# Rescheduling the per-batch copy, projection and placement steps inside the token loop, and adding dummy matmuls on TensorE around the last projection and before the expert tiles

A Trainium2 kernel in raw Bass, reviewed for correctness before it was run.

## The reference

~~~python
import numpy as np
import jax
import jax.numpy as jnp
def _softmax(x, axis=-1):
    return jax.nn.softmax(x, axis=axis)
def _gelu(x):
    return jax.nn.gelu(x, approximate=True)
def _silu(x):
    return jax.nn.silu(x)
def _sigmoid(x):
    return jax.nn.sigmoid(x)
def _layernorm(x, axis=-1, eps=1e-05):
    m = jnp.mean(x, axis=axis, keepdims=True)
    v = jnp.var(x, axis=axis, keepdims=True)
    return (x - m) / jnp.sqrt(v + eps)
def _scatter_add(tgt, idx, src, axis=0):
    return tgt.at[idx].add(src)
def _segment_sum(src, seg, n):
    return jax.ops.segment_sum(src, seg, n)
kernel_name = 'mk_vit_tower_postln_d1_tok_img768_r4_7d75a7'
def setup_inputs(seed: int=0):
    np.random.seed(seed)
    _w = jnp.asarray
    def _rec_inputs():
        import jax
        import jax.numpy as jnp
        _rk = jax.random.key(seed)
        x = 7.57192e-06 + 1.00007 * jax.random.normal(jax.random.fold_in(_rk, 1), (64, 3, 224, 224), jnp.float32)
        return x
    x = _rec_inputs()
    def _L0_tok_setup():
        import jax, jax.numpy as jnp
        import numpy as np
        IMAGE_SIZE = 224
        NUM_CHANNELS = 3
        NUM_BINS = 16
        EMBED_DIM = 192
        FILTER_SIZE = 96
        CROP = 2 * FILTER_SIZE
        BIN_SIZE = CROP * CROP // NUM_BINS
        IN_FEATURES = NUM_CHANNELS * BIN_SIZE
        SEQ_LEN = NUM_BINS + 1
        def _sorted_radial_indices(H, W):
            y, x = np.meshgrid(np.arange(H), np.arange(W), indexing='ij')
            d = np.sqrt((x - W / 2.0) ** 2 + (y - H / 2.0) ** 2).reshape(-1)
            return jnp.asarray(np.argsort(d, kind='stable'))
        def _sinusoidal_pe(seq_len, d):
            pos = np.arange(seq_len)[:, None].astype(np.float32)
            div = np.exp(np.arange(0, d, 2).astype(np.float32) * (-np.log(10000.0) / d))
            pe = np.zeros((seq_len, d), dtype=np.float32)
            pe[:, 0::2] = np.sin(pos * div)
            pe[:, 1::2] = np.cos(pos * div)
            return jnp.asarray(pe)
        key = jax.random.key(seed)
        k1, k2, k3 = jax.random.split(key, 3)
        images = jax.random.normal(k1, (64, NUM_CHANNELS, IMAGE_SIZE, IMAGE_SIZE), dtype=jnp.float32)
        cls_token = jax.random.normal(k2, (1, 1, EMBED_DIM), dtype=jnp.float32)
        W = jax.random.normal(k3, (EMBED_DIM, IN_FEATURES), dtype=jnp.float32) * 0.02
        b = jnp.zeros((EMBED_DIM,), dtype=jnp.float32)
        return {'images': images, 'cls_token': cls_token, 'W': W, 'b': b}
    _L0_tok_all = _L0_tok_setup()
    _L0_tok_in = {k: v for k, v in _L0_tok_all.items() if k in ('cls_token', 'W', 'b')}
    del _L0_tok_all
    def _L0_attn_setup():
        import jax, jax.numpy as jnp
        import numpy as np
        B, S, D, H = (8, 256, 192, 12)
        HS = D // H
        key = jax.random.key(seed)
        k1, k2, k3 = jax.random.split(key, 3)
        x = jax.random.normal(k1, (B, S, D), dtype=jnp.float32)
        W_attn = jax.random.normal(k2, (D, 3 * H * HS), dtype=jnp.float32) * 0.02
        b_attn = jnp.zeros((3 * H * HS,), dtype=jnp.float32)
        W_proj = jax.random.normal(k3, (H * HS, D), dtype=jnp.float32) * 0.02
        b_proj = jnp.zeros((D,), dtype=jnp.float32)
        return {'x': x, 'W_attn': W_attn, 'b_attn': b_attn, 'W_proj': W_proj, 'b_proj': b_proj}
    _L0_attn_all = _L0_attn_setup()
    _L0_attn_in = {k: v for k, v in _L0_attn_all.items() if k in ('W_attn', 'b_attn', 'W_proj', 'b_proj')}
    del _L0_attn_all
    def _L0_ffn_setup():
        import jax, jax.numpy as jnp
        import numpy as np
        B, N, DIM, HEADS = (4, 256, 192, 12)
        HIDDEN, E, TOPK = (768, 8, 2)
        EPS = 1e-05
        def _layernorm(x, g, b):
            mu = jnp.mean(x, axis=-1, keepdims=True)
            var = jnp.var(x, axis=-1, keepdims=True)
            return (x - mu) * jax.lax.rsqrt(var + EPS) * g + b
        key = jax.random.key(seed)
        ks = jax.random.split(key, 10)
        s = 0.02
        return {'x': jax.random.normal(ks[0], (B, N, DIM), dtype=jnp.float32), 'ln1_g': jnp.ones((DIM,), jnp.float32), 'ln1_b': jnp.zeros((DIM,), jnp.float32), 'qkv_w': jax.random.normal(ks[1], (3 * DIM, DIM), jnp.float32) * s, 'proj_w': jax.random.normal(ks[2], (DIM, DIM), jnp.float32) * s, 'proj_b': jnp.zeros((DIM,), jnp.float32), 'ln2_g': jnp.ones((DIM,), jnp.float32), 'ln2_b': jnp.zeros((DIM,), jnp.float32), 'gate_w': jax.random.normal(ks[3], (E, DIM), jnp.float32) * s, 'gate_b': jnp.zeros((E,), jnp.float32), 'w1': jax.random.normal(ks[4], (E, HIDDEN, DIM), jnp.float32) * s, 'b1': jnp.zeros((E, HIDDEN), jnp.float32), 'w2': jax.random.normal(ks[5], (E, DIM, HIDDEN), jnp.float32) * s, 'b2': jnp.zeros((E, DIM), jnp.float32)}
    _L0_ffn_all = _L0_ffn_setup()
    _L0_ffn_in = {k: v for k, v in _L0_ffn_all.items() if k in ('ln1_g', 'ln1_b', 'qkv_w', 'proj_w', 'proj_b', 'ln2_g', 'ln2_b', 'gate_w', 'gate_b', 'w1', 'b1', 'w2', 'b2')}
    del _L0_ffn_all
    return {'x': x, 'L0_tok_cls_token': _L0_tok_in['cls_token'], 'L0_tok_W': _L0_tok_in['W'], 'L0_tok_b': _L0_tok_in['b'], 'L0_attn_W_attn': _L0_attn_in['W_attn'], 'L0_attn_b_attn': _L0_attn_in['b_attn'], 'L0_attn_W_proj': _L0_attn_in['W_proj'], 'L0_attn_b_proj': _L0_attn_in['b_proj'], 'L0_ffn_ln1_g': _L0_ffn_in['ln1_g'], 'L0_ffn_ln1_b': _L0_ffn_in['ln1_b'], 'L0_ffn_qkv_w': _L0_ffn_in['qkv_w'], 'L0_ffn_proj_w': _L0_ffn_in['proj_w'], 'L0_ffn_proj_b': _L0_ffn_in['proj_b'], 'L0_ffn_ln2_g': _L0_ffn_in['ln2_g'], 'L0_ffn_ln2_b': _L0_ffn_in['ln2_b'], 'L0_ffn_gate_w': _L0_ffn_in['gate_w'], 'L0_ffn_gate_b': _L0_ffn_in['gate_b'], 'L0_ffn_w1': _L0_ffn_in['w1'], 'L0_ffn_b1': _L0_ffn_in['b1'], 'L0_ffn_w2': _L0_ffn_in['w2'], 'L0_ffn_b2': _L0_ffn_in['b2']}
def reference(x, L0_tok_cls_token, L0_tok_W, L0_tok_b, L0_attn_W_attn, L0_attn_b_attn, L0_attn_W_proj, L0_attn_b_proj, L0_ffn_ln1_g, L0_ffn_ln1_b, L0_ffn_qkv_w, L0_ffn_proj_w, L0_ffn_proj_b, L0_ffn_ln2_g, L0_ffn_ln2_b, L0_ffn_gate_w, L0_ffn_gate_b, L0_ffn_w1, L0_ffn_b1, L0_ffn_w2, L0_ffn_b2):
    import jax
    import jax.numpy as jnp
    def _L0_tok_ref(images, cls_token, W, b):
        import jax, jax.numpy as jnp
        import numpy as np
        IMAGE_SIZE = 224
        NUM_CHANNELS = 3
        NUM_BINS = 16
        EMBED_DIM = 192
        FILTER_SIZE = 96
        CROP = 2 * FILTER_SIZE
        BIN_SIZE = CROP * CROP // NUM_BINS
        IN_FEATURES = NUM_CHANNELS * BIN_SIZE
        SEQ_LEN = NUM_BINS + 1
        def _sorted_radial_indices(H, W):
            y, x = np.meshgrid(np.arange(H), np.arange(W), indexing='ij')
            d = np.sqrt((x - W / 2.0) ** 2 + (y - H / 2.0) ** 2).reshape(-1)
            return jnp.asarray(np.argsort(d, kind='stable'))
        def _sinusoidal_pe(seq_len, d):
            pos = np.arange(seq_len)[:, None].astype(np.float32)
            div = np.exp(np.arange(0, d, 2).astype(np.float32) * (-np.log(10000.0) / d))
            pe = np.zeros((seq_len, d), dtype=np.float32)
            pe[:, 0::2] = np.sin(pos * div)
            pe[:, 1::2] = np.cos(pos * div)
            return jnp.asarray(pe)
        B, C, H, Wd = images.shape
        f = jnp.fft.fftshift(jnp.fft.fft2(images))
        y, x = jnp.meshgrid(jnp.arange(H), jnp.arange(Wd), indexing='ij')
        mask = (jnp.abs(x - Wd // 2) <= FILTER_SIZE) & (jnp.abs(y - H // 2) <= FILTER_SIZE)
        f = f * mask.astype(f.dtype)
        cy, cx = (H // 2, Wd // 2)
        f = f[:, :, cy - FILTER_SIZE:cy + FILTER_SIZE, cx - FILTER_SIZE:cx + FILTER_SIZE]
        power = jnp.abs(f).astype(jnp.float32)
        idx = _sorted_radial_indices(CROP, CROP)
        power_sorted = power.reshape(B, C, CROP * CROP)[:, :, idx]
        ps = power_sorted.reshape(B, C, NUM_BINS, BIN_SIZE)
        tokens = ps.transpose(0, 2, 1, 3).reshape(B, NUM_BINS, C * BIN_SIZE)
        tokens = jnp.einsum('bnf,ef->bne', tokens, W) + b
        cls = jnp.broadcast_to(cls_token, (B, 1, EMBED_DIM))
        tokens = jnp.concatenate([cls, tokens], axis=1)
        tokens = tokens + _sinusoidal_pe(SEQ_LEN, EMBED_DIM)[None]
        return tokens
    def _L0_attn_ref(x, W_attn, b_attn, W_proj, b_proj):
        import jax, jax.numpy as jnp
        import numpy as np
        B, S, D, H = (8, 256, 192, 12)
        HS = D // H
        b, s, d = x.shape
        qkv = (x @ W_attn + b_attn).reshape(b, s, 3, H, HS)
        q, k, v = (qkv[:, :, 0], qkv[:, :, 1], qkv[:, :, 2])
        scale = jnp.sqrt(jnp.asarray(HS, dtype=x.dtype))
        scores = jnp.einsum('bqhd,bkhd->bhqk', q, k) / scale
        causal = jnp.tril(jnp.ones((s, s), dtype=bool))
        scores = jnp.where(causal, scores, -jnp.inf)
        attn = jax.nn.softmax(scores, axis=-1)
        out = jnp.einsum('bhqk,bkhd->bqhd', attn, v).reshape(b, s, H * HS)
        return out @ W_proj + b_proj
    def _L0_ffn_ref(x, ln1_g, ln1_b, qkv_w, proj_w, proj_b, ln2_g, ln2_b, gate_w, gate_b, w1, b1, w2, b2):
        import jax, jax.numpy as jnp
        import numpy as np
        B, N, DIM, HEADS = (4, 256, 192, 12)
        HIDDEN, E, TOPK = (768, 8, 2)
        EPS = 1e-05
        def _layernorm(x, g, b):
            mu = jnp.mean(x, axis=-1, keepdims=True)
            var = jnp.var(x, axis=-1, keepdims=True)
            return (x - mu) * jax.lax.rsqrt(var + EPS) * g + b
        b, n, d = x.shape
        hd = d // HEADS
        scale = hd ** (-0.5)
        h = _layernorm(x, ln1_g, ln1_b)
        qkv = h @ qkv_w.T
        qkv = qkv.reshape(b, n, 3, HEADS, hd).transpose(2, 0, 3, 1, 4)
        q, k, v = (qkv[0], qkv[1], qkv[2])
        attn = jax.nn.softmax(jnp.einsum('bhnd,bhmd->bhnm', q, k) * scale, axis=-1)
        a = jnp.einsum('bhnm,bhmd->bhnd', attn, v)
        a = a.transpose(0, 2, 1, 3).reshape(b, n, d)
        a = a @ proj_w.T + proj_b
        x = x + a
        h2 = _layernorm(x, ln2_g, ln2_b)
        t = h2.reshape(-1, d)
        T = t.shape[0]
        logits = t @ gate_w.T + gate_b
        top_val, top_idx = jax.lax.top_k(logits, TOPK)
        score = jax.nn.softmax(top_val, axis=-1)
        cw = jnp.zeros((T, E), t.dtype).at[jnp.arange(T)[:, None], top_idx].add(score)
        out = jnp.zeros_like(t)
        for e in range(E):
            he = jax.nn.gelu(t @ w1[e].T + b1[e], approximate=False)
            ye = he @ w2[e].T + b2[e]
            out = out + cw[:, e:e + 1] * ye
        return x + out.reshape(b, n, d)
    h = _L0_tok_ref(x, L0_tok_cls_token, L0_tok_W, L0_tok_b)
    h = _layernorm(h + _L0_attn_ref(h, L0_attn_W_attn, L0_attn_b_attn, L0_attn_W_proj, L0_attn_b_proj), axis=-1)
    h = _layernorm(h + _L0_ffn_ref(h, L0_ffn_ln1_g, L0_ffn_ln1_b, L0_ffn_qkv_w, L0_ffn_proj_w, L0_ffn_proj_b, L0_ffn_ln2_g, L0_ffn_ln2_b, L0_ffn_gate_w, L0_ffn_gate_b, L0_ffn_w1, L0_ffn_b1, L0_ffn_w2, L0_ffn_b2), axis=-1)
    return h
_drawn_inputs = setup_inputs
def setup_inputs(seed=0):
    import zlib
    import numpy as np
    out = dict(_drawn_inputs(seed))
    spreads = {'L0_tok_b': (0.0, 0.8),
     'L0_attn_b_attn': (0.0, 0.8),
     'L0_attn_b_proj': (0.0, 0.377),
     'L0_ffn_ln1_g': (1.0, 0.6),
     'L0_ffn_ln1_b': (0.0, 0.8),
     'L0_ffn_proj_b': (0.0, 0.1),
     'L0_ffn_ln2_g': (1.0, 0.6),
     'L0_ffn_ln2_b': (0.0, 0.745),
     'L0_ffn_gate_b': (0.0, 0.341),
     'L0_ffn_b1': (0.0, 0.754),
     'L0_ffn_b2': (0.0, 0.1)}
    factors = {}
    for name, (base, spread) in spreads.items():
        noise = np.random.default_rng([zlib.crc32(name.encode()), seed]).standard_normal(out[name].shape)
        drawn = base * np.exp(spread * noise) if base else spread * noise
        out[name] = jnp.asarray(drawn.astype(out[name].dtype))
    for name, factor in factors.items():
        out[name] = (out[name] * factor).astype(out[name].dtype)
    return out
~~~

## The kernel before

This version passed the check below.

Parts that the change does not touch are left out, as marked.

~~~python
from contextlib import ExitStack
import numpy as np
import concourse.bass as bass
from concourse import mybir
F32 = mybir.dt.float32
I32 = mybir.dt.int32
ALU = mybir.AluOpType
ACT = mybir.ActivationFunctionType
AX_X = mybir.AxisListType.X
P = 128
BATCH, CHANNELS, SIDE = 64, 3, 224
IMGS = BATCH * CHANNELS
HALF = SIDE // 2
CROP = 192
FREQ = CROP // 2 + 1
PAIR = 2 * FREQ
BINS = 16
BIN = CROP * CROP // BINS
CHUNKS = BIN // 2 // P
DIM = 192
SEQ = BINS + 1
RECORDS = FREQ * FREQ
RECORD = CHANNELS * 2 * BATCH
PATCHES = 4
PLAIN = 5
ROWS = RECORDS + PATCHES * P
EPS = 1e-5
TOKENS = BATCH * SEQ
HEADS, HEAD = 12, 16
KH = DIM // 2
HPH = HEADS // 2
UI = 8
UT = UI * SEQ
AUNITS = BATCH // UI
LANES = 4
LANE = P // LANES
HS = HPH * SEQ
SCALE = HEAD ** -0.5
EXPERTS, HIDDEN, TOPK = 8, 768, 2
HT = HIDDEN // P
REST = DIM - P
W1_COLS = HIDDEN + HIDDEN // 2 + HT
TT = -(-TOKENS // P)
TPAD = TT * P
TC = 3 * P
NC = TT // 3
MT = TOKENS * TOPK // P + EXPERTS - 1
SHARE_T = TT - 1
TAIL = TOKENS - SHARE_T * P
def constants():
# ... lines 51 to 94 left out
    return {"dft": dft, "rank_row": np.ascontiguousarray(rank_row), "swaps": swaps, "rank": rank, "causal": causal, "spread": spread, "own_v": own_v, "identity": np.eye(P, dtype=np.float32),
# ... lines 96 to 100 left out
            "iota": np.tile(np.arange(MT, dtype=np.float32), (P, 1)),
            "multiples": np.tile(P * np.arange(TT, dtype=np.float32), (P, 1)),
            "not_past": np.tile((e[None, :] <= e[:, None]).astype(np.float32), (P, 1, 1))}
# ... lines 104 to 116 left out
G_IMGS = 4
GROUPS = IMGS // G_IMGS
UNITS = IMGS // 2
PASSES = 3
PASS_GROUPS = GROUPS // PASSES
PASS_ENDS = [PASS_GROUPS * (p + 1) for p in range(PASSES)]
R_BUFS = 2
R_GROUPS = R_BUFS * PASS_GROUPS
UPG = G_IMGS // 2
PIECES = 8
PIECE = FREQ // PIECES
STORES = 16 * (PIECES + 2)
Y_RING, FOLD_RING, A_RING, UV_RING, SS_RING = 4, 2, 4, 2, 2
BODY_G = 4
BODY_U = BODY_G * UPG
S2_LAG = 2
SQ_LAG = 2
def spectrum(nc, ctx, sem, xh, table, dft_in, power, w_tok, wt, wt_in, load_constants):
    sb = lambda name, shape, dt=F32: ctx.enter_context(nc.sbuf_tensor(name, shape, dt))
    R = power[0:FREQ].rearrange("p u (k s b) -> p u k s b", s=2, b=BATCH)
# ... lines 137 to 144 left out
    ps1 = ctx.enter_context(nc.psum_tensor("ps1", [P, 2, 2, 512], F32))
    ps2 = ctx.enter_context(nc.psum_tensor("ps2", [P, 2, 2, 512], F32))
# ... lines 147 to 161 left out
    def program_sync(sp):
# ... lines 163 to 176 left out
        AHEAD = 2 * BODY_G
# ... lines 178 to 205 left out
    def program_pool(pool):
# ... lines 207 to 223 left out
        SUM_LAG = 3
        pipeline(pool, step, BODY_G, [(BODY_G, GROUPS, BODY_G)], GROUPS + SUM_LAG)
    def program_tensor(pe):
        pe.wait_ge(dft_in_s, 16)
        def first_dft(u, j):
# ... lines 229 to 232 left out
            for i in range(2):
                for chunk in range(2):
                    for part in range(2):
                        x0 = ((j % UPG) * 2 + i) * SIDE + chunk * HALF
                        col = chunk * PAIR + part * FREQ
                        last = pe.matmul(ps1[0:HALF, j % 2, i, col:col + FREQ],
                                         fold[:, j // UPG % FOLD_RING, part, x0:x0 + HALF],
                                         dft[:, part * FREQ:(part + 1) * FREQ], start=True, stop=True)
            last.then_inc(dft1_done, 1)
        def second_dft(u, j):
            pe.wait_ge(folded_done, u + 1)
            at_least(pe, uv_done, u - 1)
            src = folded[:, j % A_RING]
            pe.matmul(ps2[0:FREQ, j % 2, 0, 0:2 * PAIR], dft[:, 0:FREQ], src[:, 0], start=True, stop=True)
            out = ps2[0:FREQ, j % 2, 1, 0:2 * PAIR].rearrange("p (i c) -> p i c", i=2)
            for part in range(2):
                last = pe.matmul(out[:, :, part * FREQ:(part + 1) * FREQ], dft[:, FREQ:PAIR],
                                 src[:, 1, :, (1 - part) * FREQ:(2 - part) * FREQ], start=True, stop=True)
            last.then_inc(dft2_done, 1)
        def step(t, j):
# ... lines 253 to 257 left out
    def program_scalar(act):
# ... lines 259 to 278 left out
        ODD = S2_LAG
        SQ = ODD + SQ_LAG
        RT = SQ + 3
        def step(t, j):
# ... lines 283 to 287 left out
            if dyn or SQ <= t < UNITS + SQ:
                square(t - SQ, j - SQ)
            if (j - RT) % UPG == 0 and (dyn or t >= RT):
                root((t - RT) // UPG, (j - RT) // UPG)
        pipeline(act, step, BODY_U, [(BODY_U, UNITS, BODY_U)], UNITS + RT)
    def program_vector(dve):
# ... lines 294 to 314 left out
        ODD = S2_LAG
        def step(t, j):
            if j % UPG == 0 and (not isinstance(t, int) or t + UPG < UNITS):
                fold_odd(t // UPG + 1, j // UPG + 1)
            if not isinstance(t, int) or t < UNITS:
# ... lines 320 to 325 left out
def tokens_of_rings(nc, ctx, sem, rank_row, swaps, index_in, a, table, raw, wt, wt_in, x_all, spare, W, xT, spectrum_done):
    ps = W["psum"]
    sb = lambda name, shape, dt=F32: ctx.enter_context(nc.sbuf_tensor(name, shape, dt))
    RING, SCALED, SWAPPED = 6, 3, 3
# ... lines 330 to 346 left out
    gathered = [sem(f"gathered{i}") for i in range(RING)]
    ends_in = [sem(f"ends_in{i}") for i in range(PATCHES)]
    patch_stored = [sem(f"patch_stored{i}") for i in range(2)]
    ends_scaled_done, patch_done = sem("ends_scaled_done"), sem("patch_done")
    scaled_done, points_done, points_used, tok_out = (
        sem("scaled_done"), sem("points_done"), sem("points_used"), sem("tok_out"))
    tok_stored = sem("tok_stored")
    adds_in, adds_set, cls_set, cls_stored = sem("adds_in"), sem("adds_set"), sem("cls_set"), sem("cls_stored")
    turned, batch_set, batch_mm = sem("turned"), sem("batch_set"), sem("batch_mm")
    q_out, k_out = W["q_out"], W["k_out"]
    PAIRS = BINS // 2
    STEPS = PAIRS * CHUNKS
    PATCH_AT = 2
    def by_pairs(eng, step):
        def pair(q, jq):
            for chunk in range(CHUNKS):
                step(q * CHUNKS + chunk, jq * CHUNKS + chunk, q)
        pipeline(eng, pair, 2, [(2, PAIRS, 2)], PAIRS)
    FINISH_AT, TURN_AT, COPY_AT, PROJECT_AT, K_AT, Q_AT, CLS_TURN_AT = 2, 3, 0, 1, 4, 7, 4
    def program_sync(sp):
        spectrum_done(sp)
        for dst, src in ((ring_pos[:, :, :], a["ring_pos"]), (b_tok[:, :], a["b_tok"].to_broadcast([P, DIM])),
                         (cls[:, :], a["cls"].to_broadcast([BATCH, DIM])),
                         (cls_pos[:, :], a["cls_pos"].to_broadcast([BATCH, DIM]))):
            sp.dma_start(dst, src).then_inc(adds_in, 16)
        for t in range(PATCHES):
            sp.wait_ge(patch_done, 2 * (t + 1))
            sp.dma_start(table[RECORDS + t * P:RECORDS + (t + 1) * P, :],
                         patch[:, t % 2].rearrange("p c s b -> p (c s b)")).then_inc(patch_stored[t % 2], 16)
        ones = a["all_ones"].rearrange("(h p) n -> h (p n)", h=2)[:, 0:xT.shape[2]]
        sp.dma_start(xT[KH:KH + 1], ones[None, :, :]).then_inc(W["pads_set"], 16)
        sp.wait_ge(cls_set, 2)
        sp.dma_start(raw.rearrange("(b s) e -> b s e", s=SEQ)[:, 0, :], cls[:, :]).then_inc(cls_stored, 16)
    def store_tokens(sp):
        sp.wait_ge(tok_out, PAIRS)
        by_half = raw.rearrange("(b s) e -> b s e", s=SEQ)[:, 1:SEQ, :].rearrange("b (q h) e -> h b q e", h=2)
        for half in range(2):
            sp.dma_start(by_half[half], tok[half * BATCH:(half + 1) * BATCH, :, :]).then_inc(tok_stored, 16)
    def program_pool(pool):
# ... lines 386 to 407 left out
        for n in range(STEPS):
            step(n, n)
    def by_position(buf, first, count):
        return buf[0:KH, :, 0:TOKENS].rearrange("p h (b s) -> p h s b", s=SEQ)[:, :, bass.ds(first, count), :]
    def lanes_at(first, count):
        return xT[0:KH].rearrange("p h (b s) -> p h s b", s=LANE)[:, :, bass.ds(first, count), :]
    def program_tensor(pe):
        pe.wait_ge(wt_in, 16 * CHANNELS)
        def turn(b, j):
            if isinstance(b, int) and b == 0:
                pe.wait_ge(W["in"], W["in_n"])
                pe.wait_ge(cls_set, 2)
# ... lines 420 to 424 left out
            for h in range(2):
                last = pe.transpose(ps[0:KH, 2, h * P:h * P + rows_of], source[:, h * KH:(h + 1) * KH],
                                    W["identity"][0:rows_of, 0:rows_of])
            last.then_inc(turned, 1)
        def project(b, j):
            pe.wait_ge(batch_set, b + 1)
            at_least(pe, q_out, b)
            at_least(pe, k_out, 2 * b)
            n = BATCH if isinstance(b, int) and b == 0 else P
            for t in range(4):
                for h in range(2):
                    last = pe.matmul(ps[0:KH, 3 + t // 2, t % 2 * P:t % 2 * P + n], W["wqk"][0:KH + h, h, t * KH:(t + 1) * KH],
                                     batchT[0:KH + h, j % 2, h, 0:n], start=(h == 0), stop=(h == 1))
            last.then_inc(batch_mm, 1)
        def step(n, j, pair):
            q, chunk = j // CHUNKS, j % CHUNKS
            if q == 0 and chunk == CLS_TURN_AT:
                turn(0, 0)
            if q >= 1 and chunk == TURN_AT:
                turn(pair, q)
            if q >= 1 and chunk == PROJECT_AT:
                project(pair - 1, q - 1)
            if chunk == 0:
                at_least(pe, tok_out, pair - 1)
            pe.wait_ge(points_done, n + 1)
            for c in range(CHANNELS):
                for s in range(2):
                    last = pe.matmul(ps[:, q % 2, 0:DIM],
                                     points[:, j % SWAPPED, c, s].rearrange("p h b -> p (h b)"), wt[:, c, s, chunk, :],
                                     start=(chunk == 0 and c == 0 and s == 0),
                                     stop=(chunk == CHUNKS - 1 and c == CHANNELS - 1 and s == 1))
            last.then_inc(points_used, 1)
        for n in range(STEPS):
            step(n, n, n // CHUNKS)
        project(PAIRS - 1, PAIRS - 1)
        turn(PAIRS, PAIRS)
        project(PAIRS, PAIRS)
    def program_scalar(act):
        def batch_copies(b, j):
            if isinstance(b, int) and b == 0:
                act.wait_ge(W["in"], W["in_n"])
            cls_batch = isinstance(b, int) and b == 0
            first, count = (0, 1) if cls_batch else (2 * b - 1, 2)
            n = count * BATCH
            act.wait_ge(turned, b + 1)
            part = ps[0:KH, 2, 0:2 * P].rearrange("p (h n) -> p h n", h=2)[:, :, 0:n]
            act.activation(lanes_at(first, count), part.rearrange("p h (s b) -> p h s b", b=BATCH), ACT.Copy)
            at_least(act, batch_mm, b)
            act.activation(batchT[0:KH, j % 2, :, 0:n], part, ACT.Copy).then_inc(batch_set, 1)
        def batch_q(b, j):
            cls_batch = isinstance(b, int) and b == 0
            first, count = (0, 1) if cls_batch else (2 * b - 1, 2)
            n = count * BATCH
            act.wait_ge(batch_mm, b + 1)
            part = ps[0:KH, 3, 0:2 * P].rearrange("p (h n) -> p h n", h=2)[:, :, 0:n]
            act.activation(by_position(q_all, first, count), part.rearrange("p h (s b) -> p h s b", b=BATCH), ACT.Copy
                           ).then_inc(q_out, 1)
        def scale_ends(t):
            act.wait_ge(ends_in[t], 32)
            at_least(act, patch_done, 2 * (t - 1))
            for e in range(2):
                act.activation(ends_scaled[:, t % 2, e, :].rearrange("p (c b) -> p c b", c=CHANNELS),
                               ends(t)[:, e, :].rearrange("p (c s b) -> p c s b", c=CHANNELS, s=2)[:, :, 1, :],
                               ACT.Identity, scale=swaps[:, 0, 2 * STEPS + 2 * t + e, None]).then_inc(ends_scaled_done, 1)
        def step(n, j, pair):
            if isinstance(n, int) and j == PATCH_AT:
                for t in range(PATCHES):
                    scale_ends(t)
            act.wait_ge(gathered[j % RING], n // RING * 32 + 32)
            at_least(act, points_done, n - SCALED + 1)
            for half in range(2):
                last = act.activation(scaled[:, j % SCALED, half, :].rearrange("p (c s b) -> p c s b", c=CHANNELS, s=2),
                                      rows[:, j % RING, half, :].rearrange("p (c s b) -> p c s b", c=CHANNELS, s=2
                                                                           )[:, :, ::-1, :], ACT.Identity,
                                      scale=swaps[:, 0, bass.ds(2 * n + half, 1)])
            last.then_inc(scaled_done, 1)
            q, chunk = j // CHUNKS, j % CHUNKS
            if q >= 1 and chunk == COPY_AT:
                batch_copies(pair - 1, q - 1)
            if q >= 1 and chunk == Q_AT:
                batch_q(pair - 1, q - 1)
        act.wait_ge(index_in, 32)
        by_pairs(act, step)
        batch_copies(PAIRS - 1, PAIRS - 1)
        batch_q(PAIRS - 1, PAIRS - 1)
        batch_copies(PAIRS, PAIRS)
        batch_q(PAIRS, PAIRS)
    def program_vector(dve):
        dve.memset(batchT[KH:KH + 1, :, 1, :], 1.0).then_inc(cls_set, 1)
        dve.wait_ge(index_in, 32)
        dve.wait_ge(W["in"], W["in_n"])
        dve.wait_ge(adds_in, 64)
        dve.tensor_tensor(cls[:, :], cls[:, :], cls_pos[:, :], ALU.add).then_inc(cls_set, 1)
        dve.tensor_tensor(ring_pos[:, :, :], ring_pos[:, :, :], b_tok[:, None, :].to_broadcast([P, BINS // 2, DIM]),
                          ALU.add).then_inc(adds_set, 1)
        dve.wait_ge(adds_set, 1)
        def finish(q, j):
            dve.wait_ge(points_used, (q + 1) * CHUNKS)
            dve.tensor_tensor(tok[:, bass.ds(q, 1), :], ps[:, j % 2, None, 0:DIM], ring_pos[:, bass.ds(q, 1), :], ALU.add
                              ).then_inc(tok_out, 1)
        def batch_k(b, h):
            cls_batch = isinstance(b, int) and b == 0
            first, count = (0, 1) if cls_batch else (2 * b - 1, 2)
            n = count * BATCH
            dve.wait_ge(batch_mm, b + 1)
            part = ps[0:KH, 4, h * P:h * P + n].rearrange("p (s b) -> p s b", b=BATCH)
            dve.tensor_tensor(by_position(k_own[:, h], first, count),
                              part[:, None, :, :].to_broadcast([KH, HPH, count, BATCH]),
                              W["own"][:, :, None, None].to_broadcast([KH, HPH, count, BATCH]), ALU.mult).then_inc(k_out, 1)
        def join_ends(t):
            at_least(dve, patch_stored[t % 2], t // 2 * 16)
# ... lines 536 to 542 left out
                    op0=ALU.mult, op1=ALU.add).then_inc(patch_done, 1)
        def step(n, j, pair):
            if isinstance(n, int) and j == PATCH_AT:
                for t in range(PATCHES):
                    join_ends(t)
            dve.wait_ge(scaled_done, n + 1)
            at_least(dve, points_used, n - SWAPPED + 1)
            for half in range(2):
                kept = rows[:, j % RING, half, :].rearrange("p (d b) -> p d b", b=BATCH)
                other = scaled[:, j % SCALED, half, :].rearrange("p (d b) -> p d b", b=BATCH)
                last = dve.scalar_tensor_tensor(out=points[:, j % SWAPPED].rearrange("p c s h b -> p (c s) h b")[:, :, half, :],
                                                in0=kept, scalar=swaps[:, 1, bass.ds(2 * n + half, 1)], in1=other,
                                                op0=ALU.mult, op1=ALU.add)
            last.then_inc(points_done, 1)
            q, chunk = j // CHUNKS, j % CHUNKS
            if q >= 1 and chunk == FINISH_AT:
                finish(pair - 1, q - 1)
            for h in range(2):
                if q >= 1 and chunk == K_AT + h:
                    batch_k(pair - 1, h)
        by_pairs(dve, step)
        finish(PAIRS - 1, PAIRS - 1)
        for b in (PAIRS - 1, PAIRS):
            for h in range(2):
                batch_k(b, h)
    def done(eng):
        eng.wait_ge(cls_stored, 16)
        eng.wait_ge(tok_stored, 32)
        eng.wait_ge(turned, PAIRS + 1)
    return program_sync, program_pool, program_tensor, program_scalar, program_vector, done, store_tokens
class Chain:
    def __init__(self, eng, sem, per):
        self.eng, self.sem, self.per = eng, sem, per
    def begin(self, item):
        self.base, self.n = item * self.per, 0
    def did(self, ins):
        self.n += 1
        return ins.then_inc(self.sem, 1)
    def wait(self):
        self.eng.wait_ge(self.sem, self.base + self.n)
    def end(self):
        assert self.n == self.per, self.n
def attention_buffers(sb, space):
    sizes = [AUNITS // 2 * UI * DIM, 2 * 2 * DIM, 4 * 2 * HEADS * SEQ, 2 * LANES * P, 2 * 2 * DIM]
    at = [sum(sizes[:n]) for n in range(6)]
    v_half = lambda buf: buf.rearrange("p (u r g e) -> p u r g e", u=AUNITS // 2, g=2, r=LANES)
    return {
        "v_own": [v_half(space[0:HS, at[0]:at[1]]), v_half(sb("v_own", [HS, sizes[0]])[:])],
        "v": space[:, at[1]:at[2]].rearrange("p (r n) -> p r n", r=2),
# ... lines 592 to 601 left out
def inverse_root(pool, W, var, sem, done_before):
    pool.tensor_scalar(var, var, EPS, None, ALU.add).then_inc(sem, 1)
    pool.wait_ge(sem, done_before + 1)
    pool.tensor_tensor(var, var, W["minus_half"][:, :, None].to_broadcast([P, var.shape[1], 1]), ALU.pow
                       ).then_inc(sem, 1)
def statistics(dve, c, x, st, mv, sem):
# ... lines 608 to 619 left out
def attention(sem, name, W, B, layer, raw, x_all, ready):
    S = lambda n: sem(f"{name}_{n}")
# ... lines 622 to 627 left out
    G = AUNITS
    SCORE_BANK, TURN_BANK, VALUE_BANK, V_BANK, BACK_BANK, OWN_BANK = 0, 1, 2, 3, 3, 4
    X_BANK, QK_BANK, OUT_BANK = 4, (6, 7, 1, 2), 4
# ... lines 631 to 659 left out
    def by_units(parts, tile_part=None):
        tiles = 0
        for t in range(G + 4):
            for lag, f in parts:
                if lag <= t < G + lag:
                    f(t - lag)
            if tile_part and t >= G + 1:
                while tiles < TT and (t == G + 3 or (output_units(tiles) <= t - 4 and (t > G + 1 or tiles < 4))):
                    tile_part(tiles)
                    tiles += 1
# ... lines 670 to 685 left out
    def program_pool(pool):
        pool.wait_ge(W["in"], W["in_n"])
        pool.wait_ge(W["fills_set"], 2)
        for c in range(NC if L1 else NC + 1):
            if c < NC:
                pool.wait_ge(stat1, 2 * (c + 1))
                inverse_root(pool, W, mv[:, c * 3:c * 3 + 3, 1:2], pow1, 2 * c)
            if not L1 and c >= 1:
                pool.wait_ge(stat0, 2 * c)
                inverse_root(pool, W, B["mv_next"][:, c * 3 - 3:c * 3, 1:2], pow0, 2 * (c - 1))
# ... lines 696 to 699 left out
    def program_tensor(pe):
        pe.wait_ge(W["in"], W["in_n"])
        def x_transposes(c):
            pe.wait_ge(xin_done, c + 1)
            for h in range(2):
                at_least(pe, xT_done, 2 * c - 1 + h if c else 0)
                for i in range(3):
                    last = pe.transpose(psum[0:KH, X_BANK + h, i * P:(i + 1) * P], xin[:, c * 3 + i, h * KH:(h + 1) * KH],
                                        W["identity"])
                last.then_inc(x_tr, 1)
        def projections(c):
# ... lines 711 to 733 left out
        def own_values(u):
            pe.wait_ge(v_out, u + 1)
            at_least(pe, v_done, u)
            for r in range(LANES):
                lane = slice(r * LANE, r * LANE + SEQ)
                last = pe.matmul(psum[0:HS, OWN_BANK + r, 0:2 * DIM], W["spread"][lane, :], v[lane, u % 2, :],
                                 start=True, stop=True)
            last.then_inc(own_mm, 1)
        def scores(u):
# ... lines 743 to 745 left out
            for g in range(2):
                for h in range(2):
                    for r in range(LANES):
                        first = image(u, g, r) * SEQ
                        last = pe.matmul(psum[r * LANE:(r + 1) * LANE, SCORE_BANK, (g * 2 + h) * HS:(g * 2 + h + 1) * HS],
                                         q[:, h, first:first + LANE], k_own[:, h, :, first:first + SEQ],
                                         start=True, stop=True)
            last.then_inc(sc_mm, 1)
        def p_transposes(u):
            pe.wait_ge(exped, u + 1)
            at_least(pe, pT_done, u)
            for n in range(LANES):
                last = pe.transpose(psum[0:HS, TURN_BANK, n * P:(n + 1) * P],
                                    s[:, u % 4, n * HPH:(n + 1) * HPH, :].rearrange("p h t -> p (h t)"), W["identity"])
            last.then_inc(p_tr, 1)
        def values(u):
# ... lines 762 to 764 left out
            for g in range(2):
                for h in range(2):
                    for r in range(LANES):
                        at = (g * 2 + h) * P + r * LANE
                        last = pe.matmul(psum[r * LANE:(r + 1) * LANE, VALUE_BANK, (g * 2 + h) * KH:(g * 2 + h + 1) * KH],
                                         pT[:, u % 2, at:at + LANE],
                                         v_own[u // (G // 2)][:, u % (G // 2), r, g, h * KH:(h + 1) * KH], start=True, stop=True)
            last.then_inc(av, 1)
        def o_transposes(u):
# ... lines 774 to 776 left out
            for n in range(LANES):
                last = pe.transpose(psum[0:KH, BACK_BANK, n * P:(n + 1) * P],
                                    o[:, u % 2, n * HPH:(n + 1) * HPH, :].rearrange("p h d -> p (h d)"), W["identity"])
            last.then_inc(o_tr, 1)
        def out_projection(t):
# ... lines 782 to 875 left out
    def program_vector(dve):
        dve.wait_ge(W["in"], W["in_n"])
        def place_k(c):
            first, last_img = images_of(c)
            n = (last_img - first) * SEQ
            for h in range(2):
                dve.wait_ge(qk_mm, c * 4 + 3 + h)
                dve.tensor_tensor(k_own[:, h, :, first * SEQ:last_img * SEQ],
                                  psum[0:KH, QK_BANK[2 + h], None, 0:n].to_broadcast([KH, HPH, n]),
                                  W["own"][:, :, None].to_broadcast([KH, HPH, n]), ALU.mult).then_inc(k_dve, 1)
        if L1:
            for c in range(NC):
                place_k(c)
        marks = 1 if L1 else 2
        def mask_and_max(u):
# ... lines 891 to 893 left out
            if not L1:
                dve.tensor_tensor(s[:, u % 4], scores, W["causal"][:, None, :].to_broadcast([P, 2 * HEADS, SEQ]), ALU.add
                                  ).then_inc(maxed, 1)
                dve.wait_ge(maxed, marks * u + 1)
                scores = s[:, u % 4]
            dve.tensor_reduce(mx[:, u, :], scores, AX_X, ALU.max).then_inc(maxed, 1)
            dve.wait_ge(maxed, marks * (u + 1))
            dve.tensor_tensor(s[:, u % 4], scores, mx[:, u, :, None].to_broadcast([P, 2 * HEADS, SEQ]), ALU.subtract
                              ).then_inc(less, 1)
        def sums(u):
# ... lines 904 to 907 left out
        def share_out(u):
# ... lines 909 to 911 left out
            dve.tensor_tensor(o[:, u % 2], psum[:, VALUE_BANK, 0:2 * DIM].rearrange("p (h d) -> p h d", d=HEAD),
                              rs[:, u, :, None].to_broadcast([P, 2 * HEADS, HEAD]), ALU.mult).then_inc(o_done, 1)
        def place_v(u):
            dve.wait_ge(own_mm, u + 1)
            for r in range(0, LANES, 2):
                last = dve.tensor_tensor(v_own[u // (G // 2)][:, u % (G // 2), r:r + 2],
                                         psum[0:HS, OWN_BANK + r:OWN_BANK + r + 2, 0:2 * DIM].rearrange(
                                             "p r (g e) -> p r g e", g=2),
                                         W["own_v"][:, None, None, :].to_broadcast([HS, 2, 2, DIM]), ALU.mult)
            last.then_inc(v_done, 1)
        by_units([(1, mask_and_max), (2, sums), (1, place_v), (3, share_out)])
        for c in range(NC + 1 if L1 else NC + 2):
# ... lines 924 to 932 left out
            if 1 <= c <= NC:
                normalise(dve, c - 1, z, mv, W["normed"] if L1 else x_all, pow1, normed)
                if not L1:
                    dve.wait_ge(normed, c)
                    statistics(dve, c - 1, x_all, B["st_next"], B["mv_next"], stat0)
            if not L1 and c >= 2:
                normalise(dve, c - 2, x_all, B["mv_next"], W["normed"], pow0, xin_done)
        dve.wait_ge(normed, NC)
# ... lines 941 to 946 left out
def experts(nc, ctx, sem, W, x_all, xs, ys, out, attention_done):
    sb = lambda n, shape, dt=F32: ctx.enter_context(nc.sbuf_tensor(f"moe_{n}", shape, dt))
    S = lambda n: sem(f"moe_{n}")
# ... lines 950 to 967 left out
    both = sb("both", [P, TT + 1, EXPERTS])
    count = sb("count", [P, EXPERTS])
    over = sb("over", [P, EXPERTS, TT])
    tiles = sb("tiles", [P, EXPERTS])
# ... lines 972 to 984 left out
    w2_in, route_mm, route, e_done, counted, slot_done = (
        S("w2_in"), S("route_mm"), S("route"), S("e_done"), S("counted"), S("slot"))
    sent, row_in, x_tr, rowT_done, w1_set, h_mm, g_done, y_mm, y_done = (
        S("sent"), [S(f"row_in{i}") for i in range(4)], S("x_tr"), S("rowT"), S("w1_set"), S("h_mm"), S("g_done"),
        S("y_mm"), S("y"))
    y_stored = [S(f"y_stored{i}") for i in range(4)]
# ... lines 991 to 994 left out
    U = 4
    ROUTE_MARKS = 16
    HALVES = 2
# ... lines 998 to 1010 left out
    def program_sync(sp):
        attention_done(sp)
        for e in range(0, EXPERTS, 2):
            sp.dma_start(w2[:, e:e + 2], W["w2"][e * HT:(e + 2) * HT].rearrange("(e m) p n -> p e m n", m=HT)
                         ).then_inc(w2_in, 16)
        sp.wait_ge(sent, 16 * TOPK * TT)
        def load(i, j):
            at_least(sp, x_tr, i - 3)
# ... lines 1019 to 1032 left out
    def program_pool(pool):
        pool.wait_ge(W["xs_set"], 16)
        pool.wait_ge(slot_done, 1)
        for t in range(TT):
            for k in range(TOPK):
                n = tile_rows(t)
                pool.indirect_dma_start(out=xs, out_offset=bass.IndirectOffsetOnAxis(ap=slot[0:n, k, t, None], axis=0),
                                        in_=normed[0:n, t, :], in_offset=None).then_inc(sent, 16)
        for j in range(4):
            pool.wait_ge(y_stored[j], 16 * (MT // 4))
# ... lines 1043 to 1052 left out
    def program_tensor(pe):
# ... lines 1054 to 1056 left out
        pe.matmul(psum[:, 1, 0:(TT + 1) * EXPERTS], W["before"], both[:, :, :].rearrange("p t e -> p (t e)"),
                  start=True, stop=False)
        for ahead in range(TT):
            later = TT - ahead
            last = pe.matmul(psum[:, 1, (ahead + 1) * EXPERTS:(TT + 1) * EXPERTS].rearrange("p (t e) -> p t e", t=later),
                             W["all_ones"], both[:, ahead, None, :].to_broadcast([P, later, EXPERTS]),
                             start=False, stop=(ahead == TT - 1))
        last.then_inc(route_mm, 1)
        pe.wait_ge(cw_set, 1)
        for t in range(TT):
            last = pe.transpose(psum[0:EXPERTS, 3 + t // 4, t % 4 * P:(t % 4 + 1) * P], cw[:, t, :], W["identity"])
        last.then_inc(cw_tr, 1)
        for t in range(TT):
            if t == 0:
                pe.wait_ge(cwT_done, 3)
            at_least(pe, biased, t - 1)
            pe.matmul(psum[:, 6 + t % 2, 0:DIM], cwT[:, t * P:(t + 1) * P], W["b2"], start=True, stop=True
                      ).then_inc(b2_mm, 1)
        pe.wait_ge(biased, TT)
        pe.wait_ge(w2_in, 16 * EXPERTS // 2)
        pe.wait_ge(slot_done, 2)
        pe.wait_ge(rows_set, 1)
        def row_transposes(i, j):
            pe.wait_ge(row_in[j], i // 4 * 32 + 32)
            at_least(pe, rowT_done, 2 * i)
            pe.transpose(psum[:, 0, 0:P], rowin[:, j, 0:P], W["identity"])
            last = pe.transpose(psum[:, 0, P:2 * P], rowin[:, j, P:2 * P], W["identity"])
            last.then_inc(x_tr, 1)
        def hidden(i, j):
            pe.wait_ge(rowT_done, 2 * (i + 1))
            pe.wait_ge(w1_set, i + 1)
            at_least(pe, g_done, 2 * (i - 1))
            def block_of(m):
                return psum[:, 1 + j % 2 * 2 + m % 2, m // 2 * P:(m // 2 + 1) * P]
            for m in range(HT):
                pe.matmul(block_of(m), w1_now[:, j % 2, m * P:(m + 1) * P], rowT[:, j % 2, 0, :], start=(m < 2), stop=False)
            for m in range(HT):
                part = slice(m % 2 * REST, (m % 2 + 1) * REST)
                last = pe.matmul(block_of(m), w1_now[part, j % 2, HIDDEN + m // 2 * P:HIDDEN + (m // 2 + 1) * P],
                                 rowT[part, j % 2, 1, :], start=False, stop=(m >= HT - 2))
                if m >= HT - 2:
# ... lines 1098 to 1131 left out
    def program_vector(dve):
# ... lines 1133 to 1138 left out
        c.did(dve.tensor_tensor(logits[:, :, :], psum[:, 2, 0:TT * EXPERTS].rearrange("p (t e) -> p t e", t=TT),
                                W["gate_b"][:, None, :].to_broadcast([P, TT, EXPERTS]), ALU.add))
        c.wait()
        for t in range(TT):
# ... lines 1143 to 1152 left out
        for k in range(TOPK):
            last = dve.tensor_tensor(pick[:, k], W["iota"][:, None, 0:EXPERTS].to_broadcast([P, TT, EXPERTS]),
                                     topf[:, :, k, None].to_broadcast([P, TT, EXPERTS]), ALU.is_equal)
        c.did(last)
        c.wait()
# ... lines 1158 to 1167 left out
        dve.wait_ge(route_mm, 1)
        c.did(dve.tensor_copy(count[:, :], psum[:, 1, TT * EXPERTS:(TT + 1) * EXPERTS]))
        c.wait()
        c.did(dve.tensor_tensor(over[:, :, :], count[:, :, None].to_broadcast([P, EXPERTS, TT]),
                                W["multiples"][:, None, :].to_broadcast([P, EXPERTS, TT]), ALU.is_gt))
        c.wait()
        c.did(dve.tensor_reduce(tiles[:, :], over[:, :, :], AX_X, ALU.add))
        c.wait()
        c.did(dve.tensor_tensor(upto[:, :, :], tiles[:, None, :].to_broadcast([P, EXPERTS, EXPERTS]), W["not_past"],
                                ALU.mult))
        c.wait()
        c.did(dve.tensor_reduce(end[:, :], upto[:, :, :], AX_X, ALU.add))
        c.wait()
        dve.tensor_tensor(start[:, :], end[:, :], tiles[:, :], ALU.subtract).then_inc(sh, 1)
        dve.tensor_tensor(past[:, :, :], end[0:1, None, :].to_broadcast([1, MT, EXPERTS]),
                          W["iota"][0:1, 0:MT, None].to_broadcast([1, MT, EXPERTS]), ALU.is_le).then_inc(sh, 1)
        dve.wait_ge(sh, 2)
        dve.tensor_reduce(tile_f[:, :], past[:, :, :], AX_X, ALU.add).then_inc(sh, 1)
        dve.scalar_tensor_tensor(out=place[:, :, :], in0=start[:, None, :].to_broadcast([P, TT, EXPERTS]),
                                 scalar=float(P), in1=psum[:, 1, 0:TT * EXPERTS].rearrange("p (t e) -> p t e", t=TT),
                                 op0=ALU.mult, op1=ALU.add).then_inc(sh, 1)
# ... lines 1189 to 1200 left out
        for k in range(TOPK):
            dve.tensor_tensor(picked[:, k], pick[:, k], share[:, :, k, None].to_broadcast([P, TT, EXPERTS]),
                              ALU.mult).then_inc(sh, 1)
        dve.wait_ge(sh, 6 + 2 * TOPK)
# ... lines 1205 to 1232 left out
INPUTS = ["dft", "rank_row", "swaps", "ring_pos", "cls_pos", "causal", "spread", "own_v", "identity", "own", "before", "all_ones", "iota",
# ... lines 1234 to 1236 left out
def build(nc, a, out):
    dram = lambda name, rows, cols: nc.dram_tensor(name, (rows, cols), F32, kind="Internal").ap()
# ... lines 1239 to 1242 left out
    with ExitStack() as ctx:
        sem = lambda name: ctx.enter_context(nc.semaphore(name))
        rank_row = ctx.enter_context(nc.sbuf_tensor("rank_row", list(a["rank_row"].shape), I32))
        swaps = ctx.enter_context(nc.sbuf_tensor("swaps", list(a["swaps"].shape), F32))
        index_in, wt_in = sem("index_in"), sem("wt_in")
        power = ctx.enter_context(nc.sbuf_tensor("power", [P, R_BUFS, FREQ * 2 * BATCH], F32))
        again = power[:].rearrange("p u n -> p (u n)")
        K_SIZE = HEADS * TOKENS
        W1_SIZE, W2_SIZE = EXPERTS * W1_COLS, EXPERTS * HT * DIM
        WT_SIZE = CHANNELS * 2 * CHUNKS * DIM
        WT_AT = R_BUFS * FREQ * 2 * BATCH - WT_SIZE
# ... lines 1254 to 1258 left out
        sb = lambda n, shape, dt=F32: ctx.enter_context(nc.sbuf_tensor(n, shape, dt))
# ... lines 1260 to 1263 left out
        def constant(name, shape, *, source=None, broadcast=False):
            buf = sb(f"c_{name}", shape)
            src = a[source or name]
            loads.append((buf[:], src.to_broadcast(shape) if broadcast else src))
            return buf[:]
        shared = {}
        for name, shape in (("identity", [P, P]), ("own", [KH, HPH]), ("before", [P, P]), ("all_ones", [P, P]),
                            ("iota", [P, MT]), ("multiples", [P, TT]), ("not_past", [P, EXPERTS, EXPERTS]),
                            ("causal", [P, SEQ]), ("spread", [P, HS]), ("own_v", [HS, DIM])):
# ... lines 1273 to 1300 left out
        psum = ctx.enter_context(nc.psum_tensor("psum", [P, 8, 512], F32))
# ... lines 1302 to 1318 left out
        with ExitStack() as third:
            bufs = attention_buffers(lambda n, shape: third.enter_context(nc.sbuf_tensor(n, shape, F32)),
# ... lines 1321 to 1378 left out
def kernel(**inputs):
# ... lines 1380 to 1406 left out
    for n in INPUTS:
        v = np.ascontiguousarray(arrays[n])
        feed[f"in_{n}"] = v
        aps[n] = nc.dram_tensor(f"in_{n}", v.shape, mybir.dt.from_np(v.dtype), kind="ExternalInput").ap()
    out = nc.dram_tensor("out_0", (BATCH, SEQ, DIM), F32, kind="ExternalOutput").ap()
# ... lines 1412 to 1414 left out
~~~

## The change

The change moves each batch's copy, Q/K projection and K/Q placement into the same pair of bins that transposes the batch, so the work left after the token loop shrinks from two batches to one. A new `busy_work` helper issues matmuls of constants into a PSUM bank that nobody reads. It keeps TensorE's clock up while it would otherwise wait for the last batch copy and for the scatter of token rows. In the expert phase the dummy matmuls are held back until about two thirds of the scatter DMAs have completed, so they end near the time the first expert tile arrives.

~~~diff
--- before.py
+++ after.py
@@ -361,9 +361,9 @@
         def pair(q, jq):
             for chunk in range(CHUNKS):
                 step(q * CHUNKS + chunk, jq * CHUNKS + chunk, q)
         pipeline(eng, pair, 2, [(2, PAIRS, 2)], PAIRS)
-    FINISH_AT, TURN_AT, COPY_AT, PROJECT_AT, K_AT, Q_AT, CLS_TURN_AT = 2, 3, 0, 1, 4, 7, 4
+    FINISH_AT, TURN_AT, COPY_AT, PROJECT_AT, K_AT, Q_AT, CLS_TURN_AT = 2, 3, 5, 6, 7, 8, 3
     def program_sync(sp):
         spectrum_done(sp)
         for dst, src in ((ring_pos[:, :, :], a["ring_pos"]), (b_tok[:, :], a["b_tok"].to_broadcast([P, DIM])),
                          (cls[:, :], a["cls"].to_broadcast([BATCH, DIM])),
@@ -441,10 +441,10 @@
             if q == 0 and chunk == CLS_TURN_AT:
                 turn(0, 0)
             if q >= 1 and chunk == TURN_AT:
                 turn(pair, q)
-            if q >= 1 and chunk == PROJECT_AT:
-                project(pair - 1, q - 1)
+            if chunk == PROJECT_AT:
+                project(pair, q)
             if chunk == 0:
                 at_least(pe, tok_out, pair - 1)
             pe.wait_ge(points_done, n + 1)
             for c in range(CHANNELS):
@@ -455,11 +455,12 @@
                                      stop=(chunk == CHUNKS - 1 and c == CHANNELS - 1 and s == 1))
             last.then_inc(points_used, 1)
         for n in range(STEPS):
             step(n, n, n // CHUNKS)
-        project(PAIRS - 1, PAIRS - 1)
         turn(PAIRS, PAIRS)
+        busy_work(pe, W, ps[:, 7, :], 1)
         project(PAIRS, PAIRS)
+        busy_work(pe, W, ps[:, 7, :], 3)
     def program_scalar(act):
         def batch_copies(b, j):
             if isinstance(b, int) and b == 0:
                 act.wait_ge(W["in"], W["in_n"])
@@ -498,16 +499,14 @@
                                                                            )[:, :, ::-1, :], ACT.Identity,
                                       scale=swaps[:, 0, bass.ds(2 * n + half, 1)])
             last.then_inc(scaled_done, 1)
             q, chunk = j // CHUNKS, j % CHUNKS
-            if q >= 1 and chunk == COPY_AT:
-                batch_copies(pair - 1, q - 1)
-            if q >= 1 and chunk == Q_AT:
-                batch_q(pair - 1, q - 1)
+            if chunk == COPY_AT:
+                batch_copies(pair, q)
+            if chunk == Q_AT:
+                batch_q(pair, q)
         act.wait_ge(index_in, 32)
         by_pairs(act, step)
-        batch_copies(PAIRS - 1, PAIRS - 1)
-        batch_q(PAIRS - 1, PAIRS - 1)
         batch_copies(PAIRS, PAIRS)
         batch_q(PAIRS, PAIRS)
     def program_vector(dve):
         dve.memset(batchT[KH:KH + 1, :, 1, :], 1.0).then_inc(cls_set, 1)
@@ -557,20 +556,23 @@
             q, chunk = j // CHUNKS, j % CHUNKS
             if q >= 1 and chunk == FINISH_AT:
                 finish(pair - 1, q - 1)
             for h in range(2):
-                if q >= 1 and chunk == K_AT + h:
-                    batch_k(pair - 1, h)
+                if chunk == K_AT + h:
+                    batch_k(pair, h)
         by_pairs(dve, step)
         finish(PAIRS - 1, PAIRS - 1)
-        for b in (PAIRS - 1, PAIRS):
-            for h in range(2):
-                batch_k(b, h)
+        for h in range(2):
+            batch_k(PAIRS, h)
     def done(eng):
         eng.wait_ge(cls_stored, 16)
         eng.wait_ge(tok_stored, 32)
         eng.wait_ge(turned, PAIRS + 1)
     return program_sync, program_pool, program_tensor, program_scalar, program_vector, done, store_tokens
+def busy_work(pe, W, bank, count):
+    wide = bank.rearrange("p (r n) -> p r n", n=P)
+    for _ in range(count):
+        pe.matmul(wide, W["identity"], W["all_ones"][:, None, :].to_broadcast([P, 4, P]), start=True, stop=True)
 class Chain:
     def __init__(self, eng, sem, per):
         self.eng, self.sem, self.per = eng, sem, per
     def begin(self, item):
@@ -1075,8 +1077,10 @@
         pe.wait_ge(biased, TT)
         pe.wait_ge(w2_in, 16 * EXPERTS // 2)
         pe.wait_ge(slot_done, 2)
         pe.wait_ge(rows_set, 1)
+        pe.wait_ge(sent, 16 * 12)
+        busy_work(pe, W, psum[:, 5, :], 9)
         def row_transposes(i, j):
             pe.wait_ge(row_in[j], i // 4 * 32 + 32)
             at_least(pe, rowT_done, 2 * i)
             pe.transpose(psum[:, 0, 0:P], rowin[:, j, 0:P], W["identity"])
~~~

## The check

The check is the build for the chip, then a run in the instruction-level simulator with its race detector on. The run must end, and the outputs must be finite and agree with the reference within bounds. The ways it can end:

A. it passes
B. a data race: two accesses to the same memory (SBUF, PSUM or DRAM) that nothing orders, a PSUM bank conflict among them
C. a semaphore race: a wait that different increments can meet, or an increment or clear that is not ordered with a wait and can change what the wait sees
D. deadlock or hang: instructions wait on each other for ever, whether the build finds the cycle, the simulator stops, or the run times out
E. NaN or inf turns up in an output or on the way
F. wrong values: finite, but they differ from the reference by more than the check allows
G. a read of memory that was never written or still holds another tile's data, or an access out of bounds
H. the build refuses the kernel: no space, an operand or instruction that the hardware rules do not allow, or a check of the builder such as low-precision accumulation
I. the chip stops the program with an error

## The review, before the run

**Token loop positions.** `CHUNKS` is 2304/2/128 = 9, so positions 3, 5, 6, 7, 8 and 8 all exist. For pair q, TensorE runs `turn(q)` before step 9q+3 and `project(q)` before 9q+6. ScalarE copies at 9q+5 and places Q at 9q+8. VectorE places K at 9q+7 and 9q+8.

**Counts.** Batches 0..7 run in the loop and batch 8 after it. That gives `turned` 9, `batch_set` 9, `batch_mm` 9, `q_out` 9 and `k_out` 18, the same totals as before.

**Deadlock.**
- `turn(q)` follows `finish(q-1)` at VectorE step 9q+2, which needs `points_used` 9q. TensorE has already issued those steps.
- The copy at ScalarE step 9q+5 needs `points_done` 9q+3, `turned` q+1 and `batch_mm` q. All come from earlier work.
- `project(q)` needs `q_out` q and `k_out` 2q, both finished in pair q-1.
- `project(8)` needs `q_out` 8 and `k_out` 16, both supplied at step 71.

No cycle was found.

**PSUM banks 2, 3 and 4.** `project(b-1)` waits for `batch_set` b and still precedes `turn(b)` on TensorE, so bank 2 has been read before it is rewritten. Banks 3 and 4 are guarded by `at_least(pe, q_out, b)` and `at_least(pe, k_out, 2 * b)`. `batchT` is guarded by `at_least(act, batch_mm, b)`, and its slot parity agrees on both engines.

**Earlier first writes.** Batch 0 now reaches `xT`, `k_own` and `q_all` at steps 5, 7 and 8. `k_own` appears to reuse the power buffer. By then a gather has landed, and the gathers need the finished table. ScalarE at step 5 also waits for `points_done` 3, which follows `join_ends` on VectorE. Constants are covered by the `W["in"]` wait in `turn(0, 0)`. The bias row of `batchT` is covered by `cls_set`.

**`busy_work` operands.** The stationary operand is [128,128]. The moving operand and the output are both [128,4,128], which is 512 fp32 columns and exactly one bank. A broadcast moving operand is already used in the routing matmul.

**`busy_work` banks.**
- Bank 7 is idle in the token phase. The next user visible is `own_values`, also on TensorE.
- Bank 5 held the ninth `cw` transpose. TensorE waited for `cwT_done` 3 before going on.
- Every dummy matmul has `start=True, stop=True` and nothing reads the result, so no value can change.

**The place that deserves the least trust** is `pe.wait_ge(sent, 16 * 12)`. Pool issues `TOPK * TT` = 18 indirect DMAs back to back, each with `.then_inc(sent, 16)` and no wait between them. The final value is 288, and SP waits for exactly that with `16 * TOPK * TT`. TensorE now waits for 192, with up to six further DMAs in flight on the same semaphore.

The Trainium skill's page "DMA: Bandwidth & Descriptors" says that each of the 16 engines posts its own +1, that completion is not in issue order, and that a shared semaphore can reach a threshold through a later DMA's increments. So 192 does not identify DMAs 0 to 11, and many mixtures of the 18 can meet it.

Nothing behind the wait depends on those rows, since `row_transposes` waits on `row_in`. The danger is therefore not wrong data but a semaphore check that refuses an ambiguous wait.

The rest of the visible kernel avoids this pattern. `ends_in` has one semaphore per patch, `gathered` one per ring slot, `row_in` and `y_stored` four each. Shared DMA semaphores such as `adds_in` and `w2_in` are waited on only at their full total. This is the first visible partial wait on unordered DMA increments. It passes only if the detector treats DMAs of one queue as completing in order.

**Other risks.** No SBUF is added and the arithmetic is unchanged. A small risk remains in left-out buffer aliasing, now that the first batch writes come earlier.

Chances: A 32%, B 6%, C 55%, D 2%, E 0.5%, F 1%, G 1%, H 2%, I 0.5%.

Forecast: C

## The result

The version failed with a semaphore race.

~~~text
SemaphoreRace: PE (I-3602) waits for semaphore $216 moe_sent >= 192, which can be met by Pool (I-1351) (incremented it to 16), Pool (I-1354) (incremented it to 32), Pool (I-1357) (incremented it to 48), Pool (I-1360) (incremented it to 64), Pool (I-1363) (incremented it to 80), Pool (I-1366) (incremented it to 96), Pool (I-1369) (incremented it to 112), Pool (I-1372) (incremented it to 128), Pool (I-1375) (incremented it to 144), Pool (I-1378) (incremented it to 160), Pool (I-1381) (incremented it to 176), Pool (I-1384) (incremented it to 192) and also by Pool (I-1369) (incremented it to 112), Pool (I-1372) (incremented it to 128), Pool (I-1375) (incremented it to 144), Pool (I-1378) (incremented it to 160), Pool (I-1381) (incremented it to 176), Pool (I-1384) (incremented it to 192), Pool (I-1387) (incremented it to 208), Pool (I-1390) (incremented it to 224), Pool (I-1393) (incremented it to 240), Pool (I-1396) (incremented it to 256), Pool (I-1399) (incremented it to 272), Pool (I-1402) (incremented it to 288): on hardware the wait may pass after either.
~~~

## The repair

A later version passed the same check. Against the failing version:

~~~diff
--- before.py
+++ after.py
@@ -988,18 +988,19 @@
         S("w2_in"), S("route_mm"), S("route"), S("e_done"), S("counted"), S("slot"))
     sent, row_in, x_tr, rowT_done, w1_set, h_mm, g_done, y_mm, y_done = (
         S("sent"), [S(f"row_in{i}") for i in range(4)], S("x_tr"), S("rowT"), S("w1_set"), S("h_mm"), S("g_done"),
         S("y_mm"), S("y"))
     y_stored = [S(f"y_stored{i}") for i in range(4)]
     gathered = [S(f"gathered{t}") for t in range(TT)]
     cw_set, cw_tr, cwT_done, b2_mm, biased = S("cw_set"), S("cw_tr"), S("cwT"), S("b2_mm"), S("biased")
     rows_set, summed, stat, powed, final, out_done = (
         S("rows_set"), S("summed"), S("stat"), S("pow"), S("final"), S("out"))
+    sent_early, EARLY_T = S("sent_early"), 6
     U = 4
     ROUTE_MARKS = 16
     HALVES = 2
     def tile_rows(t):
         return P if t < SHARE_T else TAIL
     def by_tiles(eng, parts):
         lags = max(lag for lag, _ in parts)
         def step(n, j):
             for lag, f in parts:
@@ -1009,19 +1010,20 @@
         pipeline(eng, step, first, [(first, MT, U)], MT + lags)
     def expert_of(i, engine):
         return nc.values_load(tile_expert[0:1, bass.ds(i, 1)], engines=[engine], min_val=0, max_val=EXPERTS - 1,
                               skip_runtime_bounds_check_because="the table is clamped to the last expert")
     def program_sync(sp):
         attention_done(sp)
         for e in range(0, EXPERTS, 2):
             sp.dma_start(w2[:, e:e + 2], W["w2"][e * HT:(e + 2) * HT].rearrange("(e m) p n -> p e m n", m=HT)
                          ).then_inc(w2_in, 16)
-        sp.wait_ge(sent, 16 * TOPK * TT)
+        sp.wait_ge(sent_early, 16 * TOPK * EARLY_T)
+        sp.wait_ge(sent, 16 * TOPK * (TT - EARLY_T))
         def load(i, j):
             at_least(sp, x_tr, i - 3)
             sp.dma_start(rowin[:, j, 0:DIM], xs[bass.ds(i * P, P), :]).then_inc(row_in[j], 16)
             sp.dma_start(rowin[:, j, DIM:2 * P], xs[bass.ds(i * P, P), P:DIM]).then_inc(row_in[j], 16)
         def store(i, j):
             sp.wait_ge(y_done, i + 1)
             sp.dma_start(ys[bass.ds(i * P, P), :], y[:, j, :]).then_inc(y_stored[j], 16)
         by_tiles(sp, [(0, load), (3, store)])
         flat = out.rearrange("b s e -> (b s) e")
@@ -1033,19 +1035,19 @@
         sp.dma_start(flat[SHARE_T * P:TOKENS, :], normed[0:TAIL, SHARE_T, :]).then_inc(out_done, 16)
         sp.wait_ge(out_done, 16 * (NC + 1))
     def program_pool(pool):
         pool.wait_ge(W["xs_set"], 16)
         pool.wait_ge(slot_done, 1)
         for t in range(TT):
             for k in range(TOPK):
                 n = tile_rows(t)
                 pool.indirect_dma_start(out=xs, out_offset=bass.IndirectOffsetOnAxis(ap=slot[0:n, k, t, None], axis=0),
-                                        in_=normed[0:n, t, :], in_offset=None).then_inc(sent, 16)
+                                        in_=normed[0:n, t, :], in_offset=None).then_inc(sent_early if t < EARLY_T else sent, 16)
         for j in range(4):
             pool.wait_ge(y_stored[j], 16 * (MT // 4))
         pool.wait_ge(rows_set, 1)
         for t in range(TT):
             for k in range(TOPK):
                 n = tile_rows(t)
                 pool.indirect_dma_start(out=back[0:n, t, k, :], out_offset=None, in_=ys,
                                         in_offset=bass.IndirectOffsetOnAxis(ap=slot[0:n, k, t, None], axis=0)
                                         ).then_inc(gathered[t], 16)
@@ -1072,19 +1074,19 @@
             if t == 0:
                 pe.wait_ge(cwT_done, 3)
             at_least(pe, biased, t - 1)
             pe.matmul(psum[:, 6 + t % 2, 0:DIM], cwT[:, t * P:(t + 1) * P], W["b2"], start=True, stop=True
                       ).then_inc(b2_mm, 1)
         pe.wait_ge(biased, TT)
         pe.wait_ge(w2_in, 16 * EXPERTS // 2)
         pe.wait_ge(slot_done, 2)
         pe.wait_ge(rows_set, 1)
-        pe.wait_ge(sent, 16 * 12)
+        pe.wait_ge(sent_early, 16 * TOPK * EARLY_T)
         busy_work(pe, W, psum[:, 5, :], 9)
         def row_transposes(i, j):
             pe.wait_ge(row_in[j], i // 4 * 32 + 32)
             at_least(pe, rowT_done, 2 * i)
             pe.transpose(psum[:, 0, 0:P], rowin[:, j, 0:P], W["identity"])
             last = pe.transpose(psum[:, 0, P:2 * P], rowin[:, j, P:2 * P], W["identity"])
             last.then_inc(x_tr, 1)
         def hidden(i, j):
             pe.wait_ge(rowT_done, 2 * (i + 1))
~~~

## Which parts matter

Each of these was run through the same check:

- only the part of the repair at lines 997 to 997 (from `U = 4`) of the failing version: failed with a semaphore race, as before
- the repair without its part at lines 1018 to 1018 (from `sp.wait_ge(sent, 16 * TOPK * TT)`) of the failing version: deadlocked ("DeadlockException: Deadlock detected! / simulate(): machine quiescent with 20 timeline(s) still parked — deadlock: /   core 0 I-1406: parked on SemWait { wait: SyncWait { sync_type: semaphore, id: 228, ant_name: Some("moe_y_stored0"), wait_mode: sem_ge_imm, wait_value: Some(96), wait_reg: None }, receive_overhead_ns: 8 }")
- the repair without its part at lines 1042 to 1042 (from `in_=normed[0:n, t, :], in_offset=None).then_inc(sent, 16)`) of the failing version: deadlocked ("DeadlockException: Deadlock detected! / simulate(): machine quiescent with 51 timeline(s) still parked — deadlock: /   core 0 I-1407: parked on SemWait { wait: SyncWait { sync_type: semaphore, id: 228, ant_name: Some("moe_y_stored0"), wait_mode: sem_ge_imm, wait_value: Some(96), wait_reg: None }, receive_overhead_ns: 8 }")
- the repair without its part at lines 1081 to 1081 (from `pe.wait_ge(sent, 16 * 12)`) of the failing version: deadlocked ("DeadlockException: Deadlock detected! / simulate(): machine quiescent with 51 timeline(s) still parked — deadlock: /   core 0 I-1407: parked on SemWait { wait: SyncWait { sync_type: semaphore, id: 228, ant_name: Some("moe_y_stored0"), wait_mode: sem_ge_imm, wait_value: Some(96), wait_reg: None }, receive_overhead_ns: 8 }")

## Why

**The fault.** Pool's scatter loop issues `TOPK * TT` indirect DMAs. `TOKENS` is 64 × 17 = 1088, so `TT` is 9 and there are 18 DMAs. Each ends in `.then_inc(sent, 16)`, and no wait stands between them, so `sent` climbs to 288.

Before the change the only visible waiter was SP, with `sp.wait_ge(sent, 16 * TOPK * TT)`. That is the full 288, which only all 18 DMAs together can produce. The change added `pe.wait_ge(sent, 16 * 12)` on TensorE, a wait for 192 of 288.

**How the message arises.** Counted in whole DMAs, as the message counts them, 192 is any twelve completions out of eighteen. The message lists eighteen Pool instructions, I-1351 to I-1402 in steps of three, recorded as incrementing the semaphore to 16, 32 and so on up to 288.

The first set that can meet the wait is the twelve from I-1351 to I-1384. The second is the twelve from I-1369 to I-1402, the seventh to the eighteenth. In judging this wait, the checker does not treat the issue order on one queue as an order of completion. Either set reaches 192, so the wait does not identify which DMAs have finished.

**The repair.** A second semaphore, `sent_early`, takes the increments of tiles with `t < EARLY_T`. With `EARLY_T` 6 that is 12 DMAs, 192 in all. The other 6 stay on `sent`, 96 in all.

TensorE now waits for `16 * TOPK * EARLY_T` = 192 on `sent_early`, its full total. SP waits for that and for `16 * TOPK * (TT - EARLY_T)` = 96 on `sent`, also its full total. Each wait can be met by one set of increments only. This removes the ambiguity rather than hiding it, and SP still loads rows only after all 18 scatters.

**What the runs of parts show.** The declaration of `sent_early` alone changes nothing: the race remains. The other three lines belong together, and leaving out any one deadlocks. In each deadlock the printed waiter is parked on `moe_y_stored0` for 96. That is Pool's wait after its scatter loop, `16 * (MT // 4)` with `MT` 24.

- Without the SP line, SP waits for 288 on `sent`, which now ends at 96. SP's loads and stores come after that wait, so `y_stored` never rises.
- Without the Pool line, `sent_early` is never incremented. SP and TensorE both wait for 192 on it, ahead of the loads and of the row transposes.
- Without the TensorE line, TensorE waits for 192 on `sent`, which ends at 96. It never reaches `row_transposes`. SP passes its two scatter waits, but its stores need `y_done`, which the stopped tile pipeline cannot supply.

**What is not involved.** The new positions in the token loop, `project(pair, q)`, the two `busy_work` calls there and the nine dummy matmuls in bank 5 are all untouched by the repair, and the repaired version passes.

**What is not settled.** Deleting the TensorE wait alone was not run. By the code it would leave SP's full-total wait as the only visible one on `sent`. No run shows how the wait affects timing.

## On a chip

No wrong data is to be expected on a chip: what follows the wait is dummy matmuls of constants into bank 5, and the row reads have their own waits on `row_in`, behind SP's wait for all 18 scatters. The wait really could pass before the first twelve DMAs have all landed, since the Trainium skill's page "DMA: Bandwidth & Descriptors" says that the 16 engines of a DMA finish independently and that a later DMA's early increments can fill the count on a shared semaphore, so the moment at which the dummy matmuls start would vary, not the values. The harmlessness rests on the visible code alone and was not run on a chip.

## The review in hindsight

The review named the line and forecast the right letter. The deciding step was to count 18 increments of 16 with no wait between them against a wait for 192, and to conclude that "192 does not identify DMAs 0 to 11, and many mixtures of the 18 can meet it". The tool's two sets, the first twelve and the last twelve, are two such mixtures.

It also separated wrong data from a refused wait by noting that `row_transposes` waits on `row_in`, which kept its weight off a data race and wrong values.

It left one question open: "It passes only if the detector treats DMAs of one queue as completing in order." The message answers that, for this wait, it does not. The review's own observation, that shared DMA semaphores such as `adds_in` and `w2_in` are awaited at their full totals, pointed the same way. No real flaw in the argument stands out.

## What to carry to other kernels

When a new wait is added on a semaphore that several DMAs share, add up all the increments that can have reached it by then, landed or still in flight. If the threshold is below that total and nothing orders the DMAs, different subsets can meet it, and the check refuses the wait even when it only sets timing. Give the early subset its own semaphore and wait for its full total. When splitting a semaphore, move the producers and every waiter's count together: each of the three lines left out here turned the race into a deadlock.
